# A change to a kernel

A Trainium2 kernel in raw Bass for eight cores. Each change is traced through the code before it is run; then its result is given, and at the end why.

## The inputs

From the reference program:

~~~python
kernel_name = 'mk_adaln_d1_jaxref_1024_ee6137'
def setup_inputs(seed: int = 0):
    np.random.seed(seed)
    _w = jnp.asarray
    def _L0_attn_setup():
        import math
        import jax, jax.numpy as jnp
        import numpy as np
        EMB = 1024
        HEADS = 16
        HEAD_DIM = EMB // HEADS
        def _srms_norm(x, eps=1e-12):
            dtype = x.dtype
            xf = x.astype(jnp.float32)
            scale = 1.0 / math.sqrt(x.shape[-1])
            n = jnp.linalg.norm(xf * scale, axis=-1, keepdims=True)
            return (xf / jnp.maximum(n, eps)).astype(dtype)
        key = jax.random.key(seed)
        ks = jax.random.split(key, 6)
        b, l = (4, 4096)
        x = jax.random.normal(ks[0], (b, l, EMB), dtype=jnp.float32)
        std = math.sqrt(2.0 / (EMB + EMB))
        Wq = jax.random.normal(ks[1], (EMB, EMB), dtype=jnp.float32) * std
        Wk = jax.random.normal(ks[2], (EMB, EMB), dtype=jnp.float32) * std
        Wv = jax.random.normal(ks[3], (EMB, EMB), dtype=jnp.float32) * std
        Wu = jax.random.normal(ks[4], (EMB, EMB), dtype=jnp.float32) * std
        Wo = jax.random.normal(ks[5], (EMB, EMB), dtype=jnp.float32) * std
        return {'x': x, 'Wq': Wq, 'Wk': Wk, 'Wv': Wv, 'Wu': Wu, 'Wo': Wo}
    _L0_attn_in = _L0_attn_setup()
    def _L0_ffn_setup():
        import jax, jax.numpy as jnp
        import numpy as np
        QMAX = 127.0
        EPS = 1e-08
        def _quantize_per_token(x):
            amax = jnp.clip(jnp.max(jnp.abs(x), axis=-1, keepdims=True), EPS, None)
            scale = amax / QMAX
            x_q = jnp.clip(jnp.round(x / scale), -128, 127)
            return (x_q, scale)
        def _quantize_per_channel(w):
            amax = jnp.clip(jnp.max(jnp.abs(w), axis=-1, keepdims=True), EPS, None)
            scale = amax / QMAX
            w_q = jnp.clip(jnp.round(w / scale), -128, 127)
            return (w_q, scale)
        key = jax.random.key(seed)
        k1, k2, k3 = jax.random.split(key, 3)
        B, S, DIN, DOUT = (8, 4096, 1024, 1024)
        x = jax.random.normal(k1, (B, S, DIN), dtype=jnp.float32)
        weight = jax.random.normal(k2, (DOUT, DIN), dtype=jnp.float32) * 0.02
        bias = jax.random.normal(k3, (DOUT,), dtype=jnp.float32)
        return {'x': x, 'weight': weight, 'bias': bias}
    _L0_ffn_in = _L0_ffn_setup()
    _L0_c = _w((lambda *s: np.random.randn(*s).astype(np.float32) * 0.05)(8, 1024))
    _L0_wmod = _w((lambda *s: np.random.randn(*s).astype(np.float32) * 0.05)(1024, 6 * 1024) * (1024 ** -0.5))
    _d = {
        "L0_attn_x": _L0_attn_in["x"],
        "L0_attn_Wq": _L0_attn_in["Wq"],
        "L0_attn_Wk": _L0_attn_in["Wk"],
        "L0_attn_Wv": _L0_attn_in["Wv"],
        "L0_attn_Wu": _L0_attn_in["Wu"],
        "L0_attn_Wo": _L0_attn_in["Wo"],
        "L0_ffn_weight": _L0_ffn_in["weight"],
        "L0_ffn_bias": _L0_ffn_in["bias"],
        "L0_c": _L0_c,
        "L0_wmod": _L0_wmod,
    }
    _x0 = _d["L0_attn_x"]
    _d["L0_attn_x"] = jax.random.normal(jax.random.fold_in(jax.random.key(seed), 1), (8, 2048, 1024), dtype=_x0.dtype)
    del _x0
    return _d
~~~

## The kernel

This version passes the check below.

~~~python
import math
import numpy as np
import concourse.bass as bass
import concourse.mybir as mybir
from concourse.bass_utils import run_bass_kernel_spmd
F32 = mybir.dt.float32
BF16 = mybir.dt.bfloat16
F16 = mybir.dt.float16
AF = mybir.ActivationFunctionType
ALU = mybir.AluOpType
AX = mybir.AxisListType.X
D = 1024
T = 2048
NT = 4
NG = 16
NC = 8
HALF = 1536.0
UP = 1024.0
XR = 5
SR = 3
class Queue:
    def __init__(self, nc, name):
        self.sem = nc.alloc_semaphore("s_" + name)
        self.items = []
        self.n = 0
    def do(self, fn, *after, inc=True):
        self.items.append(([t for t in after if t is not None], fn, self.sem if inc else None, 1))
        if inc:
            self.n += 1
        return (self.sem, self.n)
    def dma(self, slot, out, in_, *after, add=False):
        slot.n += 16
        how = {"accum_op": ALU.add} if add else {}
        self.items.append(([t for t in after if t is not None],
                           lambda e: e.dma_start(out=out, in_=in_, **how), slot.sem, 16))
        return (slot.sem, slot.n)
    def emit(self, eng):
        seen = {}
        for after, fn, sem, step in self.items:
            need = {}
            for s, v in after:
                if v > need.get(s.name, (s, 0))[1]:
                    need[s.name] = (s, v)
            for s, v in need.values():
                if v > seen.get(s.name, 0):
                    eng.wait_ge(s, v)
                    seen[s.name] = v
            if fn is None:
                continue
            ins = fn(eng)
            if sem is not None:
                ins.then_inc(sem, step)
class Slot:
    def __init__(self, nc, name):
        self.sem = nc.alloc_semaphore("d_" + name)
        self.n = 0
def build_nc():
    nc = bass.Bass("TRN2", target_bir_lowering=False,
                   detect_race_conditions=False)
    def dram(name, shape, dt=F32, kind="ExternalInput"):
        return nc.dram_tensor(name, shape, dt, kind=kind)
    d_x = dram("x_tm", [T, D])
    d_w = {w: dram(w, [128, 2, NC, 512]) for w in ("wk", "wv", "wq", "wu")}
    d_wo = dram("wo", [128, NC, D])
    d_fw = dram("ffn_w", [128, NC, D])
    d_fb = dram("ffn_b", [1, D])
    d_c = dram("c_col", [128, NC])
    d_cr = dram("c_row", [1, D])
    d_wa = dram("wmod_a", [128, NC, 2 * D])
    d_wb = dram("wmod_b", [128, 4, NC, D])
    d_idb = dram("ident_bf", [128, 128], BF16)
    d_idh = dram("ident_h", [128, 128], F16)
    d_blk = dram("blocks_bf", [128, 128], BF16)
    d_out = dram("out_tm", [T, D], kind="ExternalOutput")
    BASE, CAP = 17440, 229368
    size = {F32: 4, BF16: 2, F16: 2}
    cur = [BASE]
    def sb(name, shape, dt=F32, at=None):
        nbytes = int(np.prod(shape[1:])) * size[dt]
        off = cur[0] if at is None else at
        if at is None:
            cur[0] = off + ((nbytes + 31) // 32) * 32
        assert off + nbytes <= CAP, f"SBUF overflow: {name} {off + nbytes - CAP}"
        return nc.alloc_sbuf_tensor_at(name, list(shape), dt, offset=off)
    h1_at = cur[0]
    h1 = sb("h1", [128, NT, NC, 512], BF16)
    wk_at = cur[0]
    wk = sb("wk_s", [128, 2, NC, 512], BF16)
    wv_at = cur[0]
    wv = sb("wv_s", [128, 2, NC, 512], BF16)
    wq_at = cur[0]
    wq = sb("wq_s", [128, 2, NC, 512], BF16)
    wu = sb("wu_s", [128, 2, NC, 512], BF16)
    wo = sb("wo_s", [128, NC, D], BF16)
    stage_at = cur[0]
    stage = [sb(f"stage{j}", [128, 2048]) for j in range(SR)]
    accb = sb("accb", [128, D])
    big = sb("big", [128, 512])
    row_g = sb("row_g", [128, D])
    rows_at = cur[0]
    row_cb = sb("row_cb", [128, D])
    row_sb = sb("row_sb", [128, D])
    row_gbb = sb("row_gbb", [128, D])
    xr = [sb(f"xr{j}", [128, D]) for j in range(XR)]
    tmp_at = cur[0]
    xh = [sb(f"xh{j}", [128, D], BF16) for j in range(4)]
    kT = [sb(f"kT{j}", [128, D], BF16) for j in range(4)]
    vT = [sb(f"vT{j}", [128, D], BF16) for j in range(4)]
    tmp_end = cur[0]
    wa = [sb(f"wa{j}", [128, 2048], at=wq_at + 8192 * j) for j in range(NC)]
    silr = sb("silr", [128, D], at=rows_at)
    junk = sb("junk", [128, D], at=rows_at + 4096)
    kT1 = [sb(f"kT1{j}", [128, D], BF16, at=h1_at + 24576 + 2048 * j) for j in range(4)]
    id_b = sb("id_b", [128, 128], BF16)
    id_h = sb("id_h", [128, 128], F16)
    blk = sb("blk", [128, 128], BF16)
    on_f = sb("on_f", [128, 128])
    c_col = sb("c_s", [128, NC])
    silc = sb("silc", [128, NC])
    sa_c = sb("sa_c", [128, NC])
    ca_c = sb("ca_c", [128, NC])
    ca1 = sb("ca1", [128, NC])
    ws_c = sb("ws_c", [128, NC])
    wm_c = sb("wm_c", [128, NC])
    wr_c = sb("wr_c", [128, NC])
    cst = sb("cst", [128, 4])
    halfc, nhalf, mhalf, upc = (cst[:, j:j + 1] for j in range(4))
    bn6 = [sb(f"bn6_{j}", [128, 12]) for j in range(4)]
    mv = [sb(f"mv{j}", [128, 2]) for j in range(4)]
    rt = [sb(f"rt{j}", [128, 1]) for j in range(4)]
    nmr = [sb(f"nmr{j}", [128, 1]) for j in range(4)]
    b6 = [sb(f"b6_{j}", [128, 12]) for j in range(2)]
    m2 = [sb(f"m2_{j}", [128, 2]) for j in range(2)]
    s2 = [sb(f"s2_{j}", [128, 2]) for j in range(2)]
    sq = [sb(f"sq_{j}", [128, 1]) for j in range(2)]
    nm = [sb(f"nm_{j}", [128, 1]) for j in range(2)]
    ve = [sb(f"ve{j}", [128, 1]) for j in range(2)]
    r2 = [sb(f"r2_{j}", [128, 1]) for j in range(2)]
    am = [sb(f"am{j}", [128, 1]) for j in range(2)]
    xs = [sb(f"xs{j}", [128, 1]) for j in range(4)]
    rs = [sb(f"rs{j}", [128, 1]) for j in range(2)]
    kv_bd = sb("kv_bd", [128, NC, 128], BF16)
    fq = sb("fq", [128, NC, D], BF16, at=wk_at)
    q_s = sb("q_s", [128, NC, 512], BF16, at=wv_at)
    u_s = [sb("u_s0", [128, NC, 512], BF16, at=wv_at + 8192),
           sb("u_s1", [128, NC, 512], BF16, at=tmp_at + 8192)]
    wi = [sb(f"wi{j}", [128, D], F16, at=tmp_at + 2048 * j) for j in range(8)]
    xq = [sb(f"xq{j}", [128, D], F16, at=stage_at + 16384 + 2048 * j) for j in range(2)]
    xqT = [sb(f"xqT{j}", [128, NC, 128], BF16, at=stage_at + 20480 + 2048 * j) for j in range(2)]
    osq = [sb(f"osq{j}", [128, 512], BF16, at=tmp_at + 16384 + 1024 * j) for j in range(2)]
    rn = [sb(f"rn{j}", [128, 512], F32, at=tmp_at + 18432 + 2048 * j) for j in range(2)]
    scr = sb("scr", [128, D], BF16, at=tmp_at + 22528)
    assert tmp_at + 24576 <= tmp_end
    h2 = [sb(f"h2_{j}", [128, D], F32, at=stage_at + 4096 * j) for j in range(4)]
    pb = [nc.alloc_psum_tensor(f"pb{i}", [128, 512], F32) for i in range(8)]
    def bank16(i, dt=BF16):
        return pb[i][:].bitcast(dt)
    PE, DVE, ACT, POOL, SP = (Queue(nc, n) for n in ("pe", "dve", "act", "pool", "sp"))
    sl_x = {POOL: [Slot(nc, f"x{j}") for j in range(XR)],
            SP: [Slot(nc, f"xb{j}") for j in range(XR)]}
    sl_f = [Slot(nc, f"fill{j}") for j in range(NT)]
    sl_o = [Slot(nc, f"o{j}") for j in range(XR)]
    sl_y = [Slot(nc, f"y{j}") for j in range(4)]
    sl_s = [Slot(nc, f"st{j}") for j in range(SR)]
    sl_a = [Slot(nc, f"a{j}") for j in range(NC)]
    sl_w = {(w, hf): Slot(nc, f"{w}{hf}") for w in ("wk", "wv", "wq", "wu") for hf in range(2)}
    sl_c = Slot(nc, "const")
    sl_k = Slot(nc, "const2")
    sl_r = Slot(nc, "crow")
    sl_b = Slot(nc, "bias")
    x_tok = {}
    x_free = {}
    def load_x(q, key, g, after):
        s = key % XR
        x_tok[key] = q.dma(sl_x[q][s], xr[s][:],
                           bass.AP(d_x, g * 128 * D, [[D, 128], [1, D]]), *after)
    w_tok = {}
    def load_w(w, dst, hf, *after):
        w_tok[w, hf] = POOL.dma(sl_w[w, hf], dst[:, hf],
                                bass.AP(d_w[w], hf * NC * 512,
                                        [[2 * NC * 512, 128], [512, NC], [1, 512]]), *after)
    st_n = [0]
    st_tok = {}
    st_free = {}
    wa_free = {}
    def load_stage(src, off, row, *after):
        n = st_n[0]
        st_n[0] += 1
        st_tok[n] = SP.dma(sl_s[n % SR], stage[n % SR][:],
                           bass.AP(src, off, [[row, 128], [1, 2048]]),
                           st_free.get(n - SR), wa_free[NC - 1], *after)
        return n
    t_c = SP.dma(sl_c, c_col[:], d_c.ap())
    t_cr = SP.dma(sl_r, silr[:], bass.AP(d_cr, 0, [[0, 128], [1, D]]))
    SP.dma(sl_k, id_b[:], d_idb.ap())
    SP.dma(sl_k, id_h[:], d_idh.ap())
    t_const = SP.dma(sl_k, blk[:], d_blk.ap())
    wa_tok = [SP.dma(sl_a[dc], wa[dc][:],
                     bass.AP(d_wa, dc * 2 * D, [[NC * 2 * D, 128], [1, 2048]])) for dc in range(NC)]
    t_ones = DVE.do(lambda e: e.memset(on_f[:], 1.0))
    t_half = DVE.do(lambda e: e.memset(halfc, HALF))
    t_half = DVE.do(lambda e: e.memset(nhalf, -HALF))
    t_up = DVE.do(lambda e: e.memset(upc, math.log(UP)))
    t_mh = DVE.do(lambda e: e.memset(mhalf, -0.5))
    t_kvz = DVE.do(lambda e: e.memset(kv_bd[:], 0.0))
    t_silr = ACT.do(lambda e: e.activation(out=silr[:], in_=silr[:], func=AF.Silu), t_cr)
    t_silc = ACT.do(lambda e: e.activation(out=silc[:], in_=c_col[:], func=AF.Silu), t_c)
    for g in range(4):
        load_x(POOL, g, g, ())
    load_w("wk", wk, 0, wa_tok[4])
    load_w("wk", wk, 1)
    xh_tok = {}
    tp_tok = {}
    ev_tok = {}
    t_mod_a = [None]
    def xhat(g):
        i, j = divmod(g, 4)
        x = xr[g % XR]
        for hf in range(2):
            t = DVE.do(lambda e, hf=hf: e.bn_stats(
                out=bn6[j][:, 6 * hf:6 * hf + 6], in_=x[:, 512 * hf:512 * hf + 512]), x_tok[g])
        t = DVE.do(lambda e: e.bn_aggr(out=mv[j][:], in_=bn6[j][:]), t)
        t = DVE.do(lambda e: e.tensor_scalar_add(out=rt[j][:], in0=mv[j][:, 1:2], scalar1=1e-5),
                   t, xh_tok.get(g - 4))
        t = DVE.do(lambda e: e.reciprocal(out=rt[j][:], in_=rt[j][:]), t)
        t = ACT.do(lambda e: e.activation(out=rt[j][:], in_=rt[j][:], func=AF.Sqrt), t)
        t = DVE.do(lambda e: e.scalar_tensor_tensor(out=nmr[j][:], in0=mv[j][:, 0:1], scalar=-1.0,
                                                    in1=rt[j][:], op0=ALU.mult, op1=ALU.mult), t)
        xh_tok[g] = x_free[g] = ACT.do(lambda e: e.activation(
            out=xh[j][:], in_=x[:], func=AF.Identity, scale=rt[j][:, 0:1], bias=nmr[j][:, 0:1]),
            t, tp_tok.get((i - 1, 3)))
    def transp(i, c):
        bank = bank16(2 + c % 2)
        for d in range(2):
            dc = 2 * c + d
            for j in range(4):
                tp = PE.do(lambda e, d=d, dc=dc, j=j: e.transpose(
                    out=bank[:, 512 * d + 128 * j:512 * d + 128 * j + 128],
                    in_=xh[j][:, 128 * dc:128 * dc + 128], identity=id_b[:]),
                    xh_tok[4 * i + j], t_const,
                    ev_tok.get((i, 2 * c - 3)) if c >= 2 else ev_tok.get((i - 1, 2 * c + 5)),
                    inc=(d == 1 and j == 3))
        tp_tok[i, c] = tp
        if i == 0:
            t = ACT.do(lambda e: e.copy(
                out=h1[:, i, 2 * c:2 * c + 2],
                in_=bank.rearrange("p (c o) -> p c o", c=2)), tp)
            ev_tok[i, 2 * c] = ev_tok[i, 2 * c + 1] = t
            return
        for d in range(2):
            dc = 2 * c + d
            ev_tok[i, dc] = ACT.do(lambda e, d=d, dc=dc: e.activation(
                out=h1[:, i, dc], in_=bank[:, 512 * d:512 * d + 512], func=AF.Identity,
                scale=ca1[:, dc:dc + 1], bias=sa_c[:, dc:dc + 1]), tp, t_mod_a[0],
                kv_tok.get((1, 3)) if i == 3 else None)
    ring = {"banks": [4, 5, 6], "n": 0, "free": {}}
    def take():
        b = ring["banks"][ring["n"] % len(ring["banks"])]
        ring["n"] += 1
        return b, ring["free"].get(b)
    def mm8(lhs, rhs, bank, *after, each=None):
        for dc in range(NC):
            t = PE.do(lambda e, dc=dc: e.matmul(pb[bank][:], lhs(dc), rhs(dc),
                                                start=(dc == 0), stop=(dc == NC - 1)),
                      *after, each(dc) if each else None, inc=(dc == NC - 1))
        return t
    k_tok, v_tok, kv_tok = {}, {}, {}
    kp_tok, vp_tok = {}, {}
    def kbuf(i, j):
        return kT1[j] if i == 1 else kT[j]
    def kproj(i, hf, j):
        b, free = take()
        t = kp_tok[i] = mm8(lambda dc: h1[:, i, dc, 128 * j:128 * j + 128], lambda dc: wk[:, hf, dc],
                            b, free, w_tok["wk", hf], each=lambda dc: ev_tok[i, dc])
        k_tok[i, j] = ring["free"][b] = ACT.do(lambda e: e.activation(
            out=kbuf(i, j)[:, 512 * hf:512 * hf + 512], in_=pb[b][:], func=AF.Relu, scale=0.125),
            t, kv_tok.get((0 if i == 2 else i - 1, j)) if i != 1 else None)
    def vproj(i, hf, j):
        b, free = take()
        t = vp_tok[i] = mm8(lambda dc: h1[:, i, dc, 128 * j:128 * j + 128], lambda dc: wv[:, hf, dc],
                            b, free, w_tok["wv", hf])
        v_tok[i, j] = ring["free"][b] = ACT.do(lambda e: e.copy(
            out=vT[j][:, 512 * hf:512 * hf + 512], in_=pb[b][:]), t, kv_tok.get((i - 1, j)))
    def kvprod(i, j):
        for p in range(NC):
            t = PE.do(lambda e, p=p: e.matmul(
                pb[p // 4][:, 128 * (p % 4):128 * (p % 4) + 128],
                kbuf(i, j)[:, 128 * p:128 * p + 128], vT[j][:, 128 * p:128 * p + 128],
                start=(i == 0 and j == 0 and p % 4 == 0),
                stop=(i == NT - 1 and j == 3 and p % 4 == 3)),
                k_tok[i, j], v_tok[i, j], inc=(p == NC - 1))
        kv_tok[i, j] = t
    b7 = [None]
    row_tok = {}
    t_acc = [None]
    acc_free = [None]
    big_free = [None]
    fold_tok = [None]
    t_gate = [None]
    def mod_piece(v, c):
        n = load_stage(d_wb, (v * NC + 2 * c) * D, 4 * NC * D, t_gate[0])
        s = stage[n % SR]
        for d in range(2):
            dc = 2 * c + d
            if dc == 0:
                t = DVE.do(lambda e, d=d: e.tensor_scalar(
                    out=accb[:], in0=s[:, 1024 * d:1024 * d + 1024], scalar1=silc[:, 0:1],
                    scalar2=None, op0=ALU.mult), st_tok[n], acc_free[0])
            else:
                t = DVE.do(lambda e, d=d, dc=dc: e.scalar_tensor_tensor(
                    out=accb[:], in0=s[:, 1024 * d:1024 * d + 1024], scalar=silc[:, dc:dc + 1],
                    in1=accb[:], op0=ALU.mult, op1=ALU.add), st_tok[n], t_acc[0])
            t_acc[0] = t
        st_free[n] = t
    def mod_row(v, hf):
        sl = slice(512 * hf, 512 * hf + 512)
        t = PE.do(lambda e: e.matmul(pb[7][:], on_f[:], accb[:, sl], start=True, stop=True),
                  t_acc[0], t_ones, b7[0])
        acc_free[0] = t
        if v == 1:
            t = DVE.do(lambda e: e.tensor_copy(out=row_sb[:, sl], in_=pb[7][:]), t)
        elif v == 2:
            t = DVE.do(lambda e: e.tensor_scalar_add(out=row_cb[:, sl], in0=pb[7][:], scalar1=1.0), t)
        else:
            dst = row_g[:, sl]
            t1 = DVE.do(lambda e: e.tensor_scalar(out=dst, in0=pb[7][:], scalar1=0.0, scalar2=2.0,
                                                  op0=ALU.is_ge, op1=ALU.mult), t, fold_tok[0])
            t2 = DVE.do(lambda e: e.scalar_tensor_tensor(out=big[:], in0=dst, scalar=1.0, in1=pb[7][:],
                                                         op0=ALU.subtract, op1=ALU.mult),
                        t1, big_free[0])
            t1 = DVE.do(lambda e: e.tensor_scalar_max(out=big[:], in0=big[:], scalar1=0.25), t2)
            t = DVE.do(lambda e: e.scalar_tensor_tensor(out=dst, in0=dst, scalar=1.0, in1=big[:],
                                                        op0=ALU.subtract, op1=ALU.mult), t1)
            b7[0] = t2
            row_tok[v, hf] = t
            big_free[0] = t
            return
        b7[0] = t
        row_tok[v, hf] = t
    def wo_piece(c):
        n = load_stage(d_wo, 2 * c * D, NC * D)
        s = stage[n % SR]
        for d in range(2):
            t = DVE.do(lambda e, d=d: e.tensor_tensor(
                out=wo[:, 2 * c + d], in0=s[:, 1024 * d:1024 * d + 1024], in1=row_g[:], op=ALU.mult),
                st_tok[n], row_tok[0, 0], row_tok[0, 1])
        st_free[n] = t
        fold_tok[0] = t
    fw_n, fw_tok, wi_free, fq_tok = {}, {}, {}, {}
    def ffn_quant(ec):
        c, d = divmod(ec, 2)
        if d == 0:
            fw_n[c] = load_stage(d_fw, 2 * c * D, NC * D)
        n = fw_n[c]
        w = stage[n % SR][:, 1024 * d:1024 * d + 1024]
        t = DVE.do(lambda e: e.tensor_reduce(
            out=wm_c[:, ec:ec + 1], in_=w, axis=AX, op=ALU.max, apply_absolute_value=True), st_tok[n])
        t = DVE.do(lambda e: e.tensor_scalar(
            out=ws_c[:, ec:ec + 1], in0=wm_c[:, ec:ec + 1], scalar1=1e-8, scalar2=1.0 / 127.0,
            op0=ALU.max, op1=ALU.mult), t)
        t = DVE.do(lambda e: e.reciprocal(out=wr_c[:, ec:ec + 1], in_=ws_c[:, ec:ec + 1]), t)
        fw_tok[ec] = DVE.do(lambda e: e.tensor_scalar(
            out=wi[ec][:], in0=w, scalar1=wr_c[:, ec:ec + 1], scalar2=HALF,
            op0=ALU.mult, op1=ALU.add), t, tp_tok[NT - 1, 3],
            kv_tok[NT - 1, 3] if ec > 3 else None)
        if d:
            st_free[n] = fw_tok[ec]
    def ffn_transp(ec):
        bank = bank16(7, F16)
        for ic in range(NC):
            tp = PE.do(lambda e, ic=ic: e.transpose(
                out=bank[:, 128 * ic:128 * ic + 128], in_=wi[ec][:, 128 * ic:128 * ic + 128],
                identity=id_h[:]), fw_tok[ec], b7[0], t_const, inc=(ic == NC - 1))
        wi_free[ec] = tp
        b7[0] = fq_tok[ec] = ACT.do(lambda e: e.activation(
            out=fq[:, :, 128 * ec:128 * ec + 128],
            in_=bank.rearrange("p (c o) -> p c o", c=NC), func=AF.Identity, bias=nhalf),
            tp, t_half, kp_tok[NT - 1])
    def wa_sum(dc):
        t = None
        for col, k in ((ca_c, 0), (sa_c, 1)):
            t = DVE.do(lambda e, col=col, k=k: e.scalar_tensor_tensor(
                out=junk[:], in0=wa[dc][:, D * k:D * k + D], scalar=1.0, in1=silr[:],
                op0=ALU.mult, op1=ALU.mult, accum_out=col[:, dc:dc + 1]), wa_tok[dc], t_silr, t,
                wa_free.get(dc - 1))
        wa_free[dc] = t
        t_mod_a[0] = DVE.do(lambda e: e.tensor_scalar_add(
            out=ca1[:, dc:dc + 1], in0=ca_c[:, dc:dc + 1], scalar1=1.0), t)
    def scale(dc):
        ev_tok[0, dc] = DVE.do(lambda e: e.tensor_scalar(
            out=h1[:, 0, dc], in0=h1[:, 0, dc], scalar1=ca1[:, dc:dc + 1], scalar2=sa_c[:, dc:dc + 1],
            op0=ALU.mult, op1=ALU.add), ev_tok[0, dc], t_mod_a[0])
    for dc in range(4):
        wa_sum(dc)
        xhat(dc)
    for c in range(4):
        transp(0, c)
    for dc in range(4, NC):
        wa_sum(dc)
        if dc == 5:
            for d in range(5):
                scale(d)
        if dc > 5:
            scale(dc - 1)
    scale(NC - 1)
    for g in range(4, 9):
        load_x(POOL, g, g, (x_free.get(g - XR),))
    load_w("wv", wv, 0)
    t_gate[0] = w_tok["wv", 0]
    mods = []
    for v in (0, 1, 2, 3):
        for c in range(4):
            mods.append(lambda v=v, c=c: mod_piece(v, c))
        if v == 3:
            mods.append(lambda: None)
        mods.append(lambda v=v: [mod_row(v, hf) for hf in range(2)])
        if v == 0:
            for c in range(4):
                mods.append(lambda c=c: wo_piece(c))
    def more_x(g, *weights):
        load_x(POOL, g, g, (x_free[g - XR],))
        for w, dst, hf in weights:
            load_w(w, dst, hf, wa_free[NC - 1])
    eight = [(hf, j) for hf in range(2) for j in range(4)]
    for n, (hf, j) in enumerate(eight):
        kproj(0, hf, j)
        if n >= 4:
            xhat(n)
    for g in (9, 10):
        more_x(g)
    load_w("wv", wv, 1)
    more_x(11)
    for c in range(4):
        transp(1, c)
    for n, (hf, j) in enumerate(eight):
        kproj(1, hf, j)
    for n, (hf, j) in enumerate(eight):
        vproj(0, hf, j)
        if n < 4:
            xhat(8 + n)
            if n == 0:
                more_x(12, ("wu", wu, 0), ("wu", wu, 1))
        if n >= 5:
            kvprod(0, n - 5)
        if n % 2:
            mods.pop(0)()
    for n, (hf, j) in enumerate(eight):
        vproj(1, hf, j)
        if n == 0:
            kvprod(0, 3)
        if n >= 5:
            kvprod(1, n - 5)
        if n < 4:
            transp(2, n)
        if n % 2:
            mods.pop(0)()
    for n, (hf, j) in enumerate(eight):
        kproj(2, hf, j)
        if n == 0:
            kvprod(1, 3)
        if n < 4:
            if n:
                more_x(12 + n, *([("wq", wq, n - 1)] if n < 3 else []))
            xhat(12 + n)
        if n % 2:
            mods.pop(0)()
    for n, (hf, j) in enumerate(eight):
        vproj(2, hf, j)
        if n >= 5:
            kvprod(2, n - 5)
        if n < 4:
            transp(3, n)
        if n % 2:
            mods.pop(0)()
    for n, (hf, j) in enumerate(eight):
        kproj(3, hf, j)
        if n == 0:
            kvprod(2, 3)
        if n % 2:
            mods.pop(0)()
    fquant = [lambda ec=ec: ffn_quant(ec) for ec in range(NC)]
    for n, (hf, j) in enumerate(eight):
        vproj(3, hf, j)
        if n >= 5:
            kvprod(3, n - 5)
        if mods:
            mods.pop(0)()
    u_tok, q_tok, ou_tok, o_tok = {}, {}, {}, {}
    w_done, f_done = {}, {}
    o_free, s_free = {}, {}
    osq_tok, ln_tok, rn_tok, ot_tok, s_tok = {}, {}, {}, {}, {}
    t_kv = [None]
    x_t, u_bank = {}, {}
    def qproj(i, ec):
        b, free = take()
        t = mm8(lambda dc: wq[:, ec // 4, dc, 128 * (ec % 4):128 * (ec % 4) + 128],
                lambda dc: h1[:, i, dc], b, free, w_tok["wq", ec // 4])
        if i == 0:
            q_tok[i, ec] = ring["free"][b] = DVE.do(lambda e: e.tensor_scalar(
                out=q_s[:, ec], in0=pb[b][:], scalar1=0.0, scalar2=0.125, op0=ALU.max, op1=ALU.mult),
                t, vp_tok[NT - 1])
            return
        q_tok[i, ec] = ring["free"][b] = ACT.do(lambda e: e.activation(
            out=q_s[:, ec], in_=pb[b][:], func=AF.Relu, scale=0.125), t, vp_tok[NT - 1],
            ou_tok.get((i - 1, ec)))
    def uproj(i, ec):
        b, free = take()
        t = mm8(lambda dc: wu[:, ec // 4, dc, 128 * (ec % 4):128 * (ec % 4) + 128],
                lambda dc: h1[:, i, dc], b, free, w_tok["wu", ec // 4])
        u_bank[i, ec] = b, t
    def usilu(i, ec):
        b, t = u_bank[i, ec]
        u_tok[i, ec] = ring["free"][b] = ACT.do(lambda e: e.activation(
            out=u_s[i % 2][:, ec], in_=pb[b][:], func=AF.Silu), t, vp_tok[NT - 1], kv_tok[NT - 1, 3],
            w_done.get(4 * (i - 2) + 3), wi_free[NC - 1] if i else None)
        ou_tok[i, ec] = DVE.do(lambda e: e.tensor_tensor(
            out=u_s[i % 2][:, ec], in0=q_s[:, ec], in1=u_s[i % 2][:, ec], op=ALU.mult),
            ot_tok[8 * i + ec], u_tok[i, ec])
    def ohead(i, p):
        b = p % 2
        n = 8 * i + p
        o_tok[i, p] = PE.do(lambda e: e.matmul(pb[b][:], kv_bd[:, p], q_s[:, p], start=True, stop=True),
                            q_tok[i, p], t_kv[0], o_free.get(b))
        osq_tok[n] = ACT.do(lambda e: e.activation(out=osq[n % 2][:], in_=pb[b][:], func=AF.Square,
                                                   scale=UP),
                            o_tok[i, p], s_tok.get(n - 2), kv_tok[NT - 1, 3])
    def shead(i, p):
        b = p % 2
        n = 8 * i + p
        s_tok[n] = PE.do(lambda e: e.matmul(pb[2][:], blk[:], osq[n % 2][:], start=True, stop=True),
                         osq_tok[n], ln_tok.get(n - 1), t_const, ev_tok[NT - 1, 7])
        ln_tok[n] = t = ACT.do(lambda e: e.activation(
            out=rn[n % 2][:], in_=pb[2][:], func=AF.Ln, scale=1.0 / 64.0),
            s_tok[n], ot_tok.get(n - 2))
        rn_tok[n] = ACT.do(lambda e: e.activation(
            out=rn[n % 2][:], in_=rn[n % 2][:], func=AF.Exp, scale=-0.5, bias=upc), t, t_up)
        ot_tok[n] = o_free[b] = DVE.do(lambda e: e.scalar_tensor_tensor(
            out=q_s[:, p], in0=rn[n % 2][:], scalar=1e12, in1=pb[b][:],
            op0=ALU.min, op1=ALU.mult), rn_tok[n], o_tok[i, p])
    def last_head(i):
        shead(i, 7)
        usilu(i, 0)
    def xunit(i, n):
        if n < 8:
            qproj(i, n)
            if n > 1:
                shead(i, n - 2)
            if n:
                ohead(i, n - 1)
        else:
            uproj(i, n - 8)
            if n == 8:
                shead(i, 6)
                ohead(i, 7)
                if i == 0:
                    last_head(0)
            else:
                usilu(i, n - 8)
    xq_tok, xqT_tok, y_tok, t_tok = {}, {}, {}, {}
    h_tok, hb_tok, r_tok, am_tok, x_p, sq_tok = {}, {}, {}, {}, {}, {}
    acts = {}
    def wproj(g, hf, act=False):
        i, j = divmod(g, 4)
        x = xr[(NG + g) % XR]
        a = g % 2
        acts[g] = act
        b, free = take()
        t = mm8(lambda dc: u_s[i % 2][:, dc, 128 * j:128 * j + 128],
                lambda dc: wo[:, dc, 512 * hf:512 * hf + 512], b, free, ou_tok[i, 7], fold_tok[0])
        w_done[g] = t
        sl = slice(512 * hf, 512 * hf + 512)
        if act:
            x_t[g, hf] = ring["free"][b] = DVE.do(lambda e: e.scalar_tensor_tensor(
                out=x[:, sl], in0=pb[b][:], scalar=1.0, in1=x[:, sl], op0=ALU.mult, op1=ALU.add,
                accum_out=s2[a][:, hf:hf + 1]), t, x_tok[NG + g])
        else:
            x_t[g, hf] = ring["free"][b] = DVE.do(lambda e: e.tensor_tensor(
                out=x[:, sl], in0=pb[b][:], in1=x[:, sl], op=ALU.add), t, x_tok[NG + g])
    def norm1(g):
        x = xr[(NG + g) % XR]
        a = g % 2
        if acts[g]:
            t = DVE.do(lambda e: e.tensor_scalar(
                out=nm[a][:], in0=s2[a][:, 0:1], scalar1=s2[a][:, 1:2], scalar2=-1.0 / D,
                op0=ALU.add, op1=ALU.mult), x_t[g, 0], x_t[g, 1])
            sq_tok[g] = ACT.do(lambda e: e.activation(
                out=scr[:], in_=x[:], func=AF.Square, bias=nm[a][:, 0:1], accum_out=sq[a][:]),
                t, kv_tok[NT - 1, 3])
            tv, var, k = sq_tok[g], sq[a], 1.0 / D
            mean, op = nm[a], ALU.add
        else:
            for hf in range(2):
                t = DVE.do(lambda e, hf=hf: e.bn_stats(out=b6[a][:, 6 * hf:6 * hf + 6],
                                                      in_=x[:, 512 * hf:512 * hf + 512]), x_t[g, hf])
            t = DVE.do(lambda e: e.bn_aggr(out=m2[a][:], in_=b6[a][:]), t)
            tv, var, k = t, m2[a][:, 1:2], 1.0
            mean, op = m2[a], ALU.subtract
        tv = POOL.do(lambda e: e.tensor_scalar(out=ve[a][:], in0=var[:, 0:1], scalar1=k, scalar2=1e-5,
                                               op0=ALU.mult, op1=ALU.add), tv)
        r_tok[g] = POOL.do(lambda e: e.tensor_tensor(out=r2[a][:], in0=ve[a][:], in1=mhalf,
                                                     op=ALU.pow), tv, t_mh, hb_tok.get(g - 2))
        h_tok[g] = DVE.do(lambda e: e.scalar_tensor_tensor(
            out=h2[g % 4][:], in0=x[:], scalar=mean[:, 0:1], in1=row_cb[:], op0=op, op1=ALU.mult),
            row_tok[2, 1], y_out.get(g - 4), t, fw_tok[7])
    def norm2(g):
        a = g % 2
        h = h2[g % 4]
        t = hb_tok[g] = DVE.do(lambda e: e.scalar_tensor_tensor(
            out=h[:], in0=h[:], scalar=r2[a][:, 0:1], in1=row_sb[:],
            op0=ALU.mult, op1=ALU.add), h_tok[g], r_tok[g], row_tok[1, 1])
        t = DVE.do(lambda e: e.tensor_reduce(out=am[a][:], in_=h[:], axis=AX, op=ALU.max,
                                             apply_absolute_value=True), t)
        t = DVE.do(lambda e: e.tensor_scalar(out=xs[g % 4][:], in0=am[a][:], scalar1=1e-8,
                                             scalar2=1.0 / 127.0, op0=ALU.max, op1=ALU.mult),
                   t, y_tok.get(g - 4))
        am_tok[g] = DVE.do(lambda e: e.reciprocal(out=rs[a][:], in_=xs[g % 4][:]),
                           t, xq_tok.get(g - 2))
    def quant(g):
        a = g % 2
        xq_tok[g] = ACT.do(lambda e: e.activation(
            out=xq[a][:], in_=h2[g % 4][:], func=AF.Identity, scale=rs[a][:, 0:1], bias=halfc),
            am_tok[g], t_half, t_tok.get(g - 2), fw_tok[NC - 1])
    def tquant(g):
        a = g % 2
        bank = bank16(7, F16)
        for ic in range(NC):
            tp = PE.do(lambda e, ic=ic: e.transpose(
                out=bank[:, 128 * ic:128 * ic + 128], in_=xq[a][:, 128 * ic:128 * ic + 128],
                identity=id_h[:]), xq_tok[g], b7[0], inc=(ic == NC - 1))
        t_tok[g] = tp
        b7[0] = xqT_tok[g] = ACT.do(lambda e: e.activation(
            out=xqT[a][:], in_=bank.rearrange("p (c o) -> p c o", c=NC), func=AF.Identity,
            bias=nhalf), tp, f_done.get(g - 2), fw_tok[NC - 1])
    def fproj(g, hf):
        key = NG + g
        x = xr[key % XR]
        a = g % 2
        b, free = take()
        sl = slice(512 * hf, 512 * hf + 512)
        t = mm8(lambda ic: xqT[a][:, ic], lambda ic: fq[:, ic, sl], b, free, xqT_tok[g], fq_tok[7])
        f_done[g] = t
        y_tok[g] = ring["free"][b] = DVE.do(lambda e: e.scalar_tensor_tensor(
            out=h2[g % 4][:, sl], in0=pb[b][:], scalar=xs[g % 4][:, 0:1], in1=row_g[:, sl],
            op0=ALU.mult, op1=ALU.mult), t, row_tok["gws"])
        if hf:
            y_out[g] = POOL.dma(sl_y[g % 4], out_rows(g), h2[g % 4][:], y_tok[g], x_out[g], add=True)
    y_out, x_out, fill_tok = {}, {}, {}
    def out_rows(g):
        return bass.AP(d_out, g * 128 * D, [[D, 128], [1, D]])
    def fill():
        for i in range(NT):
            fill_tok[i] = SP.dma(sl_f[i], bass.AP(d_out, i * 512 * D, [[D, 128], [128 * D, 4], [1, D]]),
                                 bass.AP(row_gbb, 0, [[D, 128], [0, 4], [1, D]]), row_tok["gbb"])
    def residual(g):
        key = NG + g
        x_out[g] = POOL.dma(sl_o[key % XR], out_rows(g), xr[key % XR][:], x_t[g, 0], x_t[g, 1],
                            fill_tok[g // 4], add=True)
        if g + XR < NG:
            load_x(SP, key + XR, g + XR, (x_out[g], h_tok[g], sq_tok.get(g)))
    kvprod(NT - 1, 3)
    for b in range(2):
        for s in range(2):
            src = bass.AP(pb[b], 64 * s * 512 + 64 * s, [[512, 64], [128, 4], [1, 64]])
            t_kv[0] = DVE.do(lambda e, b=b, s=s, src=src: e.tensor_copy(
                out=kv_bd[64 * s:64 * s + 64, 4 * b:4 * b + 4, 64 * s:64 * s + 64], in_=src),
                kv_tok[NT - 1, 3], t_kvz)
    o_free[0] = o_free[1] = t_kv[0]
    ring["banks"] = [4, 5, 6, 3]
    ring["n"] = 0
    ring["free"][3] = ev_tok[NT - 1, 7]
    for g in range(XR):
        load_x(SP, NG + g, g, (x_free.get(NG + g - XR),))
    t_bias = SP.dma(sl_b, row_gbb[:], bass.AP(d_fb, 0, [[0, 128], [1, D]]))
    def last_rows():
        row_tok["gbb"] = DVE.do(lambda e: e.tensor_tensor(out=row_gbb[:], in0=row_gbb[:], in1=row_g[:],
                                                          op=ALU.mult), t_bias, row_tok[3, 0], row_tok[3, 1])
        for ec in range(NC):
            t = DVE.do(lambda e, ec=ec: e.tensor_scalar(
                out=accb[:, 128 * ec:128 * ec + 128], in0=id_b[:], scalar1=ws_c[:, ec:ec + 1],
                scalar2=None, op0=ALU.mult), t_const, acc_free[0], fw_tok[ec])
        t_dg[0] = t
    t_dg = [None]
    def last_row():
        t = t_dg[0]
        for hf in range(2):
            sl = slice(512 * hf, 512 * hf + 512)
            tm = PE.do(lambda e, sl=sl: e.matmul(pb[7][:], on_f[:], accb[:, sl], start=True, stop=True),
                       t, b7[0])
            b7[0] = row_tok["gws"] = DVE.do(lambda e, sl=sl: e.tensor_tensor(
                out=row_g[:, sl], in0=pb[7][:], in1=row_g[:, sl], op=ALU.mult), tm, row_tok["gbb"])
    for n in range(16):
        xunit(0, n)
        if mods:
            mods.pop(0)()
        if fquant and n > 5:
            fquant.pop(0)()
        if n > 7:
            ffn_transp(n - 8)
    last_rows()
    fill()
    for g in range(NG):
        i, j = divmod(g, 4)
        act = j >= 2 or i == NT - 1
        X = [lambda n=n: xunit(i + 1, n) for n in range(4 * j, 4 * j + 4)] if i + 1 < NT else []
        if g > 1:
            tquant(g - 2)
        if X:
            X[0]()
        wproj(g, 0, act)
        if X and j == 2:
            last_head(i + 1)
        wproj(g, 1, act)
        norm1(g)
        if X:
            X[1]()
        if g > 1:
            fproj(g - 2, 0)
        norm2(g)
        if X:
            X[2]()
        if g > 1:
            fproj(g - 2, 1)
        quant(g)
        residual(g)
        if X:
            X[3]()
        if g == 0:
            last_row()
    for g in (NG - 2, NG - 1):
        tquant(g)
        fproj(g, 0)
        fproj(g, 1)
    SP.do(None, *[y_out[g] for g in range(NG)], inc=False)
    with nc.Block() as block:
        @block.sync
        def _(eng):
            SP.emit(eng)
        @block.gpsimd
        def _(eng):
            POOL.emit(eng)
        @block.vector
        def _(eng):
            DVE.emit(eng)
        @block.scalar
        def _(eng):
            ACT.emit(eng)
        @block.tensor
        def _(eng):
            PE.emit(eng)
    return nc
def _layout(w):
    return np.ascontiguousarray(w.T.reshape(8, 128, 2, 512).transpose(1, 2, 0, 3))
def kernel(L0_attn_x, L0_attn_Wq, L0_attn_Wk, L0_attn_Wv, L0_attn_Wu,
           L0_attn_Wo, L0_ffn_weight, L0_ffn_bias, L0_c, L0_wmod):
    import ml_dtypes
    bf = ml_dtypes.bfloat16
    x = np.ascontiguousarray(np.asarray(L0_attn_x, dtype=np.float32))
    wmod = np.asarray(L0_wmod, np.float32).reshape(8, 128, 6, 1024)
    shared = {
        "wq": _layout(np.asarray(L0_attn_Wq, np.float32)),
        "wk": _layout(np.asarray(L0_attn_Wk, np.float32)),
        "wv": _layout(np.asarray(L0_attn_Wv, np.float32)),
        "wu": _layout(np.asarray(L0_attn_Wu, np.float32)),
        "wo": np.ascontiguousarray(
            np.asarray(L0_attn_Wo, np.float32).T.reshape(8, 128, 1024).transpose(1, 0, 2)),
        "ffn_w": np.ascontiguousarray(
            np.asarray(L0_ffn_weight, np.float32).reshape(8, 128, 1024).transpose(1, 0, 2)),
        "ffn_b": np.ascontiguousarray(np.asarray(L0_ffn_bias, np.float32).reshape(1, 1024)),
        "wmod_a": np.ascontiguousarray(
            wmod.reshape(1024, 6, 8, 128)[:, [1, 0]].transpose(3, 2, 1, 0)).reshape(128, 8, 2048),
        "wmod_b": np.ascontiguousarray(wmod[:, :, [2, 3, 4, 5]].transpose(1, 2, 0, 3)),
        "ident_bf": np.eye(128).astype(bf),
        "ident_h": np.eye(128).astype(np.float16),
        "blocks_bf": np.kron(np.eye(2), np.ones((64, 64))).astype(bf),
    }
    carr = np.asarray(L0_c, np.float32)
    in_maps = []
    for b in range(8):
        m = dict(shared)
        m["x_tm"] = np.ascontiguousarray(x[b])
        m["c_row"] = np.ascontiguousarray(carr[b:b + 1])
        m["c_col"] = np.ascontiguousarray(carr[b].reshape(8, 128).T)
        in_maps.append(m)
    nc = build_nc()
    res = run_bass_kernel_spmd(nc, in_maps, core_ids=list(range(8)))
    return np.stack([np.asarray(res.results[b]["out_tm"]) for b in range(8)])
~~~

## The check

Each version is built for the chip and then run in the instruction-level simulator with its race detector on. The run must end, and the outputs must be finite and agree with the reference within bounds. A version can fail by a data race, a semaphore race, a deadlock, NaN or inf, wrong values, a read of memory that it has not written, or a refusal by the build. The simulator fills memory that was never written with NaN and refuses most reads of bytes that still belong to an earlier tile.

## Change 1, to the kernel above

~~~diff
--- before.py
+++ after.py
@@ -110,7 +110,9 @@
     wa = [sb(f"wa{j}", [128, 2048], at=wq_at + 8192 * j) for j in range(NC)]
     silr = sb("silr", [128, D], at=rows_at)
     junk = sb("junk", [128, D], at=rows_at + 4096)
+    xe = {g: sb(f"xe{g}", [128, D], at=h1_at + 16384 + 4096 * (g - 5)) for g in (5, 6, 7)}
     kT1 = [sb(f"kT1{j}", [128, D], BF16, at=h1_at + 24576 + 2048 * j) for j in range(4)]
+    c_row = sb("c_row", [1, D], at=tmp_at)
     id_b = sb("id_b", [128, 128], BF16)
     id_h = sb("id_h", [128, 128], F16)
     blk = sb("blk", [128, 128], BF16)
@@ -163,18 +165,30 @@
     sl_y = [Slot(nc, f"y{j}") for j in range(4)]
     sl_s = [Slot(nc, f"st{j}") for j in range(SR)]
     sl_a = [Slot(nc, f"a{j}") for j in range(NC)]
-    sl_w = {(w, hf): Slot(nc, f"{w}{hf}") for w in ("wk", "wv", "wq", "wu") for hf in range(2)}
+    sl_w = {(w, hf): Slot(nc, f"{w}{hf}") for w in ("wv", "wq", "wu") for hf in range(2)}
+    sl_e = {g: Slot(nc, f"xe{g}") for g in (5, 6, 7)}
+    sl_k8 = [Slot(nc, f"wk{dc}") for dc in range(NC)]
     sl_c = Slot(nc, "const")
     sl_k = Slot(nc, "const2")
     sl_r = Slot(nc, "crow")
     sl_b = Slot(nc, "bias")
     x_tok = {}
     x_free = {}
+    def xbuf(g):
+        return xe[g] if g in xe else xr[g % XR]
+    def x_prev(g):
+        return g - 2 * XR if g - XR in xe else g - XR
     def load_x(q, key, g, after):
         s = key % XR
+        if key in xe:
+            x_tok[key] = q.dma(sl_e[key], xe[key][:], bass.AP(d_x, g * 128 * D, [[D, 128], [1, D]]), *after)
+            return
         x_tok[key] = q.dma(sl_x[q][s], xr[s][:],
                            bass.AP(d_x, g * 128 * D, [[D, 128], [1, D]]), *after)
     w_tok = {}
+    def load_wk(dc):
+        w_tok["wk", dc] = POOL.dma(sl_k8[dc], wk[:, :, dc],
+                                   bass.AP(d_w["wk"], dc * 512, [[2 * NC * 512, 128], [NC * 512, 2], [1, 512]]))
     def load_w(w, dst, hf, *after):
         w_tok[w, hf] = POOL.dma(sl_w[w, hf], dst[:, hf],
                                 bass.AP(d_w[w], hf * NC * 512,
@@ -191,7 +205,7 @@
                            st_free.get(n - SR), wa_free[NC - 1], *after)
         return n
     t_c = SP.dma(sl_c, c_col[:], d_c.ap())
-    t_cr = SP.dma(sl_r, silr[:], bass.AP(d_cr, 0, [[0, 128], [1, D]]))
+    t_cr = SP.dma(sl_r, c_row[:], d_cr.ap())
     SP.dma(sl_k, id_b[:], d_idb.ap())
     SP.dma(sl_k, id_h[:], d_idh.ap())
     t_const = SP.dma(sl_k, blk[:], d_blk.ap())
@@ -203,32 +217,39 @@
     t_up = DVE.do(lambda e: e.memset(upc, math.log(UP)))
     t_mh = DVE.do(lambda e: e.memset(mhalf, -0.5))
     t_kvz = DVE.do(lambda e: e.memset(kv_bd[:], 0.0))
-    t_silr = ACT.do(lambda e: e.activation(out=silr[:], in_=silr[:], func=AF.Silu), t_cr)
+    for hf in range(2):
+        t = PE.do(lambda e, hf=hf: e.matmul(pb[4 + hf][:], on_f[0:1, :], c_row[:, 512 * hf:512 * hf + 512],
+                                            start=True, stop=True), t_cr, t_ones)
+        t_silr = ACT.do(lambda e, hf=hf: e.activation(out=silr[:, 512 * hf:512 * hf + 512], in_=pb[4 + hf][:],
+                                                      func=AF.Silu), t)
     t_silc = ACT.do(lambda e: e.activation(out=silc[:], in_=c_col[:], func=AF.Silu), t_c)
     for g in range(4):
         load_x(POOL, g, g, ())
-    load_w("wk", wk, 0, wa_tok[4])
-    load_w("wk", wk, 1)
+    for g in range(4, 8):
+        for dc in (2 * g - 8, 2 * g - 7):
+            load_wk(dc)
+        load_x(POOL, g, g, ())
     xh_tok = {}
     tp_tok = {}
     ev_tok = {}
     t_mod_a = [None]
+    nm_tok = {}
     def xhat(g):
         i, j = divmod(g, 4)
-        x = xr[g % XR]
+        x = xbuf(g)
         for hf in range(2):
             t = DVE.do(lambda e, hf=hf: e.bn_stats(
                 out=bn6[j][:, 6 * hf:6 * hf + 6], in_=x[:, 512 * hf:512 * hf + 512]), x_tok[g])
-        t = DVE.do(lambda e: e.bn_aggr(out=mv[j][:], in_=bn6[j][:]), t)
-        t = DVE.do(lambda e: e.tensor_scalar_add(out=rt[j][:], in0=mv[j][:, 1:2], scalar1=1e-5),
-                   t, xh_tok.get(g - 4))
-        t = DVE.do(lambda e: e.reciprocal(out=rt[j][:], in_=rt[j][:]), t)
-        t = ACT.do(lambda e: e.activation(out=rt[j][:], in_=rt[j][:], func=AF.Sqrt), t)
-        t = DVE.do(lambda e: e.scalar_tensor_tensor(out=nmr[j][:], in0=mv[j][:, 0:1], scalar=-1.0,
-                                                    in1=rt[j][:], op0=ALU.mult, op1=ALU.mult), t)
+        t = DVE.do(lambda e: e.bn_aggr(out=mv[j][:], in_=bn6[j][:]), t, nm_tok.get(g - 4))
+        t = POOL.do(lambda e: e.tensor_scalar(out=rt[j][:], in0=mv[j][:, 1:2], scalar1=1e-5, scalar2=None,
+                                              op0=ALU.add), t, xh_tok.get(g - 4))
+        t = POOL.do(lambda e: e.tensor_tensor(out=rt[j][:], in0=rt[j][:], in1=mhalf, op=ALU.pow), t, t_mh)
+        t = nm_tok[g] = POOL.do(lambda e: e.tensor_scalar(
+            out=nmr[j][:], in0=mv[j][:, 0:1], scalar1=rt[j][:, 0:1], scalar2=-1.0,
+            op0=ALU.mult, op1=ALU.mult), t)
         xh_tok[g] = x_free[g] = ACT.do(lambda e: e.activation(
             out=xh[j][:], in_=x[:], func=AF.Identity, scale=rt[j][:, 0:1], bias=nmr[j][:, 0:1]),
-            t, tp_tok.get((i - 1, 3)))
+            t, tp_tok.get((i - 1, 3)), t_silr if g < 2 else None)
     def transp(i, c):
         bank = bank16(2 + c % 2)
         for d in range(2):
@@ -238,7 +259,8 @@
                     out=bank[:, 512 * d + 128 * j:512 * d + 128 * j + 128],
                     in_=xh[j][:, 128 * dc:128 * dc + 128], identity=id_b[:]),
                     xh_tok[4 * i + j], t_const,
-                    ev_tok.get((i, 2 * c - 3)) if c >= 2 else ev_tok.get((i - 1, 2 * c + 5)),
+                    *([ev_tok.get((i, 2 * c - 3 - k)) for k in range(2)] if c >= 2 else
+                      [ev_tok.get((i - 1, 2 * c + 5 - k)) for k in range(2)]),
                     inc=(d == 1 and j == 3))
         tp_tok[i, c] = tp
         if i == 0:
@@ -249,6 +271,11 @@
             return
         for d in range(2):
             dc = 2 * c + d
+            if i == 1 and d:
+                ev_tok[i, dc] = DVE.do(lambda e, d=d, dc=dc: e.tensor_scalar(
+                    out=h1[:, i, dc], in0=bank[:, 512 * d:512 * d + 512], scalar1=ca1[:, dc:dc + 1],
+                    scalar2=sa_c[:, dc:dc + 1], op0=ALU.mult, op1=ALU.add), tp, t_mod_a[0])
+                continue
             ev_tok[i, dc] = ACT.do(lambda e, d=d, dc=dc: e.activation(
                 out=h1[:, i, dc], in_=bank[:, 512 * d:512 * d + 512], func=AF.Identity,
                 scale=ca1[:, dc:dc + 1], bias=sa_c[:, dc:dc + 1]), tp, t_mod_a[0],
@@ -264,6 +291,7 @@
                                                 start=(dc == 0), stop=(dc == NC - 1)),
                       *after, each(dc) if each else None, inc=(dc == NC - 1))
         return t
+    b7 = [None]
     k_tok, v_tok, kv_tok = {}, {}, {}
     kp_tok, vp_tok = {}, {}
     def kbuf(i, j):
@@ -271,10 +299,26 @@
     def kproj(i, hf, j):
         b, free = take()
         t = kp_tok[i] = mm8(lambda dc: h1[:, i, dc, 128 * j:128 * j + 128], lambda dc: wk[:, hf, dc],
-                            b, free, w_tok["wk", hf], each=lambda dc: ev_tok[i, dc])
+                            b, free, w_tok["wk", NC - 1], each=lambda dc: ev_tok[i, dc])
         k_tok[i, j] = ring["free"][b] = ACT.do(lambda e: e.activation(
             out=kbuf(i, j)[:, 512 * hf:512 * hf + 512], in_=pb[b][:], func=AF.Relu, scale=0.125),
             t, kv_tok.get((0 if i == 2 else i - 1, j)) if i != 1 else None)
+    k_free = {}
+    def k_first(units):
+        units = list(zip((4, 5, 6, 0, 1, 7), units))
+        last = {}
+        for dc in range(NC):
+            for b, (hf, j) in units:
+                last[b] = PE.do(lambda e, b=b, hf=hf, j=j, dc=dc: e.matmul(
+                    pb[b][:], h1[:, 0, dc, 128 * j:128 * j + 128], wk[:, hf, dc],
+                    start=(dc == 0), stop=(dc == NC - 1)),
+                    ev_tok[0, dc], w_tok["wk", dc], t_silr, inc=(dc == NC - 1))
+        for b, (hf, j) in units:
+            k_tok[0, j] = k_free[b] = ACT.do(lambda e, b=b, hf=hf, j=j: e.activation(
+                out=kT[j][:, 512 * hf:512 * hf + 512], in_=pb[b][:], func=AF.Relu, scale=0.125), last[b])
+        for b in ring["banks"]:
+            ring["free"][b] = k_free[b]
+        b7[0] = k_free[7]
     def vproj(i, hf, j):
         b, free = take()
         t = vp_tok[i] = mm8(lambda dc: h1[:, i, dc, 128 * j:128 * j + 128], lambda dc: wv[:, hf, dc],
@@ -288,9 +332,8 @@
                 kbuf(i, j)[:, 128 * p:128 * p + 128], vT[j][:, 128 * p:128 * p + 128],
                 start=(i == 0 and j == 0 and p % 4 == 0),
                 stop=(i == NT - 1 and j == 3 and p % 4 == 3)),
-                k_tok[i, j], v_tok[i, j], inc=(p == NC - 1))
+                k_tok[i, j], v_tok[i, j], k_free[0], k_free[1], inc=(p == NC - 1))
         kv_tok[i, j] = t
-    b7 = [None]
     row_tok = {}
     t_acc = [None]
     acc_free = [None]
@@ -391,20 +434,21 @@
             out=h1[:, 0, dc], in0=h1[:, 0, dc], scalar1=ca1[:, dc:dc + 1], scalar2=sa_c[:, dc:dc + 1],
             op0=ALU.mult, op1=ALU.add), ev_tok[0, dc], t_mod_a[0])
     for dc in range(4):
+        xhat(dc)
         wa_sum(dc)
-        xhat(dc)
     for c in range(4):
         transp(0, c)
+    for dc in range(3):
+        scale(dc)
     for dc in range(4, NC):
         wa_sum(dc)
+        scale(dc - 1)
         if dc == 5:
-            for d in range(5):
-                scale(d)
-        if dc > 5:
-            scale(dc - 1)
+            xhat(4)
     scale(NC - 1)
-    for g in range(4, 9):
-        load_x(POOL, g, g, (x_free.get(g - XR),))
+    for g in range(5, 8):
+        xhat(g)
+    load_x(POOL, 8, 8, (x_free[x_prev(8)],))
     load_w("wv", wv, 0)
     t_gate[0] = w_tok["wv", 0]
     mods = []
@@ -418,14 +462,13 @@
             for c in range(4):
                 mods.append(lambda c=c: wo_piece(c))
     def more_x(g, *weights):
-        load_x(POOL, g, g, (x_free[g - XR],))
+        load_x(POOL, g, g, (x_free[x_prev(g)],))
         for w, dst, hf in weights:
             load_w(w, dst, hf, wa_free[NC - 1])
     eight = [(hf, j) for hf in range(2) for j in range(4)]
-    for n, (hf, j) in enumerate(eight):
+    k_first(eight[:6])
+    for hf, j in eight[6:]:
         kproj(0, hf, j)
-        if n >= 4:
-            xhat(n)
     for g in (9, 10):
         more_x(g)
     load_w("wv", wv, 1)
~~~

### Trace

1. Hunks in order.
- New aliases: `xe[5..7]` at `h1_at + 16384 + 4096*(g-5)`; `c_row` [1, D] fp32 at `tmp_at`.
- New slots `sl_e`, `sl_k8`; helpers `xbuf`, `x_prev`; `load_x` sends keys 5, 6, 7 to `xe`; `load_wk` loads `wk[:, :, dc]`.
- `t_cr` loads `c_row`; `silr` comes from two K=1 matmuls into `pb[4]`, `pb[5]` and two ACT Silu.
- POOL loads x0..7 and eight `wk` pieces with no waits.
- `xhat`: the `rt`/`nmr` chain moves to POOL; new `nm_tok`; `t_silr` wait for g < 2.
- `transp`: waits on two `ev_tok`; for i == 1, d == 1 the evacuation moves to DVE.
- `kproj` waits on `w_tok["wk", NC - 1]`; new `k_first` on banks 4, 5, 6, 0, 1, 7; `kvprod` waits on `k_free[0]`, `k_free[1]`.
- Main order: `xhat(4..7)` move ahead of the K projections; `more_x` uses `x_prev`.

2. Bytes of the aliases. `h1` is 4 × 8 × 512 × 2 = 32768 bytes, 8192 per i. Relative to `h1_at`: `xe[5]` = [16384, 20480), `xe[6]` = [20480, 24576), `xe[7]` = [24576, 28672). `h1[:, 2]` = [16384, 24576), `h1[:, 3]` = [24576, 32768). `kT1[0]` and `kT1[1]` cover [24576, 28672), the bytes of `xe[7]`. All are placed with `at=`, so the cursor does not grow.

3. Is `xe` overwritten while still read? Its readers are DVE `bn_stats` and the ACT activation `xh_tok[g]`, which follows `bn_stats` through `bn_aggr` and the POOL chain. `kT1[0]` is written by ACT in `kproj(1, 0, 0)` after `t`, a PE group waiting on `ev_tok[1, dc]`, which waits on `tp`; the transposes of `transp(1, c)` wait on `xh_tok[4 * i + j]`, so on `xh_tok[7]`. The writes of `h1[:, 2]` wait on transposes issued later on PE than those. The `xh_tok[4 * i + j]` wait closes both overlaps.

4. `c_row` against `xh`. `c_row` spans 4096 bytes, so `xh[0]` and `xh[1]` (2048 each). ACT writes them after `t_silr if g < 2`. `t_silr` is the hf = 1 Silu (ACT value 2), which waits on PE value 2, the second matmul. The Trainium skill, page "TensorE: Matmul & The Clock Gate", states that matmuls start and end in program order, so both reads of `c_row` are over. `on_f[0:1, :]` and `c_row` are both fp32 at partition 0, and the output is 128 × 512 fp32, one bank. `wa_sum` waits on `t_silr`, and `k_first` waits on it before rewriting banks 4 and 5.

5. The x ring. `x_prev(8)` = 3 (slot 3), `x_prev(9)` = 4 (slot 4), `x_prev(10)` = 0, `x_prev(11)` = 1, `x_prev(12)` = 2, `x_prev(13)` = 8 (slot 3), `x_prev(15)` = 10 (slot 0). Each names the last user of that slot, and each `x_free` key exists when traced. The second-phase loads, keys 16..20, wait on `x_free` 11..15 as before, and none of these keys is in `xe`.

6. The POOL chain. `[128, 1]` SBUF operands only, no PSUM; each instruction waits on the one before through `t`. `mv[j]` is protected by `nm_tok.get(g - 4)`; `rt[j]` and `nmr[j]` by `xh_tok.get(g - 4)`. `bn6[j]` is rewritten without a wait on the earlier `bn_aggr`, on the same engine and unchanged in form; the `wa_sum` waits between them on later DVE values cover g = 4. Whether `ALU.pow` and a pointer scalar on GpSimd differ in accuracy, the Trainium skill does not say; the formula (var + 1e-5)^-0.5 and -mean × rt is unchanged.

7. Deadlock in the new order? POOL: loads, chains 0..3, chain 4 waiting on `xh_tok[0]`. ACT: Silu, `xh` 0..3, four copies of `transp(0, c)`, then `xh` 4 waiting on `tp_tok[0, 3]` and `nm_tok[4]`. DVE `scale(0..2)` waits on ACT copies that stand before `xh` 4. `k_first` waits on `scale(dc)`, which needs nothing from later PE or ACT work. Every token points to an earlier traced instruction, so no cycle forms.

8. The `wk` loads. Each piece has its own semaphore, value 16. `k_first` waits on `w_tok["wk", dc]` for every dc on PE, so the later `kproj` wait on piece 7 alone is sufficient: PE has already passed all eight. The source pattern steps `NC * 512` per hf and starts at `dc * 512`, matching [128, 2, NC, 512].

9. `k_first` banks. Six groups use six distinct banks, each with `start=(dc == 0)`. `ring["free"]` for 4, 5, 6 and `b7[0]` take the ACT evacuation tokens; `kvprod` waits on `k_free[0]` and `k_free[1]` before its `start` matmuls into `pb[0]`, `pb[1]`. `k_tok[0, 0]` and `k_tok[0, 1]` end as the hf = 1 tokens; j = 2, 3 are renewed by `kproj(0, 1, j)`. Reuse of these banks is ordered throughout.

10. `transp(1, c)` evacuation. With c = 0, `bank = bank16(2)`, a bf16 view [128, 1024] of the 2 KiB bank `pb[2]`. For d = 0, ACT reads `bank[:, 0:512]`, bytes [0, 1024), after `tp, t_mod_a[0]`. For d = 1, DVE reads `bank[:, 512:1024]`, bytes [1024, 2048), after `tp, t_mod_a[0]`. Does anything order the two? The DVE instruction does not name `ev_tok[1, 0]`. Its DVE predecessors are `xhat(7)`'s `bn_stats` and `bn_aggr`, with waits on `x_tok[7]` and `nm_tok[3]`, both earlier than `tp`. The ACT instruction waits on DVE only for `t_mod_a[0]`, from `wa_sum(7)`. Both are released by the same PE increment and cover all 128 partitions of one bank.

11. Consequence. The Trainium skill, page "PSUM — Partial Sum Buffer", states that any two different engines on one bank and quadrant at once raise a collision error, a ScalarE read with a VectorE read included, even on disjoint columns. The same unordered pair recurs for c = 1 on `pb[3]`, c = 2 on `pb[2]`, c = 3 on `pb[3]`. The new two-token wait (`ev_tok[1, 1]` and `ev_tok[1, 0]` for c = 2) protects the bank only against the next PE writes, not the two readers against each other. In the passing version both halves were read by ACT alone.

12. Remaining tokens. `transp(2, 0)` waits on `ev_tok[1, 5]`, `ev_tok[1, 4]` (bank 2) and `transp(2, 1)` on `ev_tok[1, 7]`, `ev_tok[1, 6]` (bank 3), the right pairs. `vproj(1, ...)` has no `each`, but PE has passed all `ev_tok[1, dc]` in `kproj(1, ...)`.

13. Weighing. The aliases, the ring, the POOL chain and `k_first` close on named waits. The fault left is the ACT and DVE read of one PSUM bank in `transp(1, 0)`, unordered on every schedule and met first at `pb[2]`. The doubt is whether the detector reports a read against a read. The forecast is a PSUM bank conflict, reported as a data race.

Verdict before the run: it fails with a data race (chance of passing: 30 in 100).

### Result

The version failed with a data race.

~~~text
PsumBankConflict: PSUM bank conflict (core 0): Activation READ(pb2) and the earlier DVE READ(pb2) both use PSUM bank 2, partitions 0-31, and nothing orders them: the earlier instruction is DVE instruction #63 and engine Activation is only synchronized with DVE instructions through #62.
Prior Instruction I-682 : DVE TensorScalarPtr out=[dt.bfloat16@h1_43_set+4608:[[16384, 128], [1, 512]]] in=[dt.bfloat16@pb2_set+512:[[1024, 128], [1, 512]], dt.float32@ca1_101_set+1:[[8, 128], [1, 1]], dt.float32@sa_c_99_set+1:[[8, 128], [1, 1]]] op0=AluOpType.mult reverse0=False op1=AluOpType.add reverse1=False apply_transpose=False is_tensor_scalar_addr=False is_scalar_tensor_tensor=False is_tensor_tensor_scan=False negate_second_output=False  update:S[s_dve]++1
Current Instruction I-1542 : ACT Activation out=[dt.bfloat16@h1_43_set+4096:[[16384, 128], [1, 512]]] in=[dt.bfloat16@pb2_set:[[1024, 128], [1, 512]], dt.float32@sa_c_99_set:[[8, 128], [1, 1]], dt.float32@ca1_101_set:[[8, 128], [1, 1]], 0] func=ActivationFunctionType.Identity  update:S[s_act]++1
~~~

## Trying a fix

Steps 10 and 11 found this. DVE #63, I-682, reads `pb2_set+512` into `h1` element 4608, dc = 1; ACT I-1542 reads `pb2_set` into 4096, dc = 0. A repair can order these readers; the DVE line serves every c, so `pb[3]` is mended too.

~~~diff
--- before.py
+++ after.py
@@ -275,5 +275,5 @@
                 ev_tok[i, dc] = DVE.do(lambda e, d=d, dc=dc: e.tensor_scalar(
                     out=h1[:, i, dc], in0=bank[:, 512 * d:512 * d + 512], scalar1=ca1[:, dc:dc + 1],
-                    scalar2=sa_c[:, dc:dc + 1], op0=ALU.mult, op1=ALU.add), tp, t_mod_a[0])
+                    scalar2=sa_c[:, dc:dc + 1], op0=ALU.mult, op1=ALU.add), tp, t_mod_a[0], ev_tok[i, dc - 1])
                 continue
             ev_tok[i, dc] = ACT.do(lambda e, d=d, dc=dc: e.activation(
~~~

The DVE read now waits for ACT's read of the same bank, and two tokens already guard the next transposes into it. `ev_tok[1, dc - 1]` is traced just before, and that ACT instruction waits only on the transposes and `t_mod_a[0]`, so no cycle forms. No byte or semaphore is added. What remains is a second fault hidden behind the first, in the POOL chain or the aliases; the recount of their waits found none. Chance of passing: 88 in 100.

The patched version passed the check.

The pass confirms that ordering the two reads of each bank was enough for the check, which found no second fault behind them; it was not run on a chip. The patch cures the fault: DVE keeps its half, and its read follows ACT's. It gives up the overlap of the two reads of one bank, which was the fault. Issuing the DVE half first and making ACT wait for it would order the same pair.

## Why change 1 failed

The rule that decides the case comes from the Trainium skill, page "PSUM — Partial Sum Buffer": two different engines may not use one bank and quadrant at once, even for two reads of disjoint columns. By that page, when they overlap on a chip, the run ends with a collision error and the readers mostly get wrong data (not run). In the original kernel ACT alone read both halves, so its own queue kept the reads apart.

The trace in hindsight. Steps 10 and 11 decided it, and both hold: the first found the unordered pair, the second supplied the rule.

The result settles the doubt of step 13: the detector reports a read against a read in one bank. The repeats at c = 1, 2, 3 in step 11 follow from the code, but no run showed them: the message names only the first pair, and the patch orders all four at once. Step 6 left the accuracy of `ALU.pow` on GpSimd open; the patched version keeps that chain and passes, which settles it for the simulator only. The trace named no second fault, and the pass showed none.

To carry over. When a PSUM evacuation is split between ScalarE and VectorE, check which bank each read falls in. Two reads of one bank that share a 32-partition quadrant need one engine or a wait between the readers.
